# A change to a kernel

A Trainium2 kernel in raw Bass. Each change is traced through the code before it is run; then its result is given, and at the end why.

## The reference

~~~python
import numpy as np
import jax
import jax.numpy as jnp
def _softmax(x, axis=-1):
    return jax.nn.softmax(x, axis=axis)
def _gelu(x):
    return jax.nn.gelu(x, approximate=True)
def _silu(x):
    return jax.nn.silu(x)
def _sigmoid(x):
    return jax.nn.sigmoid(x)
def _layernorm(x, axis=-1, eps=1e-05):
    m = jnp.mean(x, axis=axis, keepdims=True)
    v = jnp.var(x, axis=axis, keepdims=True)
    return (x - m) / jnp.sqrt(v + eps)
def _scatter_add(tgt, idx, src, axis=0):
    return tgt.at[idx].add(src)
def _segment_sum(src, seg, n):
    return jax.ops.segment_sum(src, seg, n)
kernel_name = 'mk_gnn_preln_d2_gnn_r16_e65abf'
def setup_inputs(seed: int=0):
    np.random.seed(seed)
    _w = jnp.asarray
    def _rec_inputs():
        import jax
        import jax.numpy as jnp
        _gk = jax.random.key(seed)
        x = -0.000202 + 1 * jax.random.normal(jax.random.fold_in(_gk, 1), (3125, 128), jnp.float32)
        _s = jax.random.randint(jax.random.fold_in(_gk, 2), (50000,), 0, 3125, jnp.int32)
        _d = jax.random.randint(jax.random.fold_in(_gk, 3), (50000,), 0, 3125, jnp.int32)
        _loop = jnp.arange(3125, dtype=jnp.int32)
        src = jnp.concatenate([_s, _d, _loop])
        dst = jnp.concatenate([_d, _s, _loop])
        _o = jnp.argsort(dst, stable=True)
        src = src[_o]
        dst = dst[_o]
        edge_type_4 = jax.random.randint(jax.random.fold_in(_gk, 14), (103125,), 0, 4, jnp.int32)
        return (x, src, dst, edge_type_4)
    x, src, dst, edge_type_4 = _rec_inputs()
    def _L0_gnn_setup():
        import jax, jax.numpy as jnp
        import numpy as np
        N_NODES = 3125
        N_EDGES = 37500
        IN_DIM = 128
        HOP_NUM = 10
        ALPHA = 0.1
        key = jax.random.key(seed)
        k_h, k_d, k_r, k_src, k_dst = jax.random.split(key, 5)
        h = jax.random.normal(k_h, (N_NODES, IN_DIM), dtype=jnp.float32)
        d = jax.random.uniform(k_d, (N_NODES,), dtype=jnp.float32)
        layer_reg = jax.random.uniform(k_r, (HOP_NUM,), dtype=jnp.float32)
        src = jax.random.randint(k_src, (N_EDGES,), 0, N_NODES, dtype=jnp.int64)
        dst = jax.random.randint(k_dst, (N_EDGES,), 0, N_NODES, dtype=jnp.int64)
        return {'h': h, 'd': d, 'layer_reg': layer_reg, 'src': src, 'dst': dst}
    _L0_gnn_all = _L0_gnn_setup()
    _L0_gnn_in = {k: v for k, v in _L0_gnn_all.items() if k in ('layer_reg',)}
    del _L0_gnn_all
    def _L1_gnn_setup():
        import jax, jax.numpy as jnp
        import numpy as np
        N_NODES = 3125
        N_EDGES = 37500
        DIM = 128
        N_EDGE_TYPES = 4
        N_STEPS = 4
        def _gru_cell(x, h, w_ih, w_hh, b_ih, b_hh):
            gi = x @ w_ih.T + b_ih
            gh = h @ w_hh.T + b_hh
            i_r, i_z, i_n = jnp.split(gi, 3, axis=-1)
            h_r, h_z, h_n = jnp.split(gh, 3, axis=-1)
            r = jax.nn.sigmoid(i_r + h_r)
            z = jax.nn.sigmoid(i_z + h_z)
            n = jnp.tanh(i_n + r * h_n)
            return (1.0 - z) * n + z * h
        def _step(embedding, src, dst, etype, W_msg, b_msg, w_ih, w_hh, b_ih, b_hh):
            n = embedding.shape[0]
            m = (embedding @ W_msg.T + b_msg).reshape(n, N_EDGE_TYPES, DIM)
            q = m[src, etype]
            r = jax.ops.segment_sum(q, dst, num_segments=n)
            return _gru_cell(r, embedding, w_ih, w_hh, b_ih, b_hh)
        key = jax.random.key(seed)
        ks = jax.random.split(key, 9)
        bound = 1.0 / np.sqrt(DIM)
        return {'embedding': jax.random.normal(ks[0], (N_NODES, DIM), dtype=jnp.float32), 'edge_uv': jax.random.randint(ks[1], (2, N_EDGES), 0, N_NODES, dtype=jnp.int64), 'edge_type': jax.random.randint(ks[2], (N_EDGES,), 0, N_EDGE_TYPES, dtype=jnp.int64), 'W_msg': jax.random.uniform(ks[3], (DIM * N_EDGE_TYPES, DIM), jnp.float32, -bound, bound), 'b_msg': jax.random.uniform(ks[4], (DIM * N_EDGE_TYPES,), jnp.float32, -bound, bound), 'w_ih': jax.random.uniform(ks[5], (3 * DIM, DIM), jnp.float32, -bound, bound), 'w_hh': jax.random.uniform(ks[6], (3 * DIM, DIM), jnp.float32, -bound, bound), 'b_ih': jax.random.uniform(ks[7], (3 * DIM,), jnp.float32, -bound, bound), 'b_hh': jax.random.uniform(ks[8], (3 * DIM,), jnp.float32, -bound, bound)}
    _L1_gnn_all = _L1_gnn_setup()
    _L1_gnn_in = {k: v for k, v in _L1_gnn_all.items() if k in ('W_msg', 'b_msg', 'w_ih', 'w_hh', 'b_ih', 'b_hh')}
    del _L1_gnn_all
    return {'x': x, 'src': src, 'dst': dst, 'edge_type_4': edge_type_4, 'L0_gnn_layer_reg': _L0_gnn_in['layer_reg'], 'L1_gnn_W_msg': _L1_gnn_in['W_msg'], 'L1_gnn_b_msg': _L1_gnn_in['b_msg'], 'L1_gnn_w_ih': _L1_gnn_in['w_ih'], 'L1_gnn_w_hh': _L1_gnn_in['w_hh'], 'L1_gnn_b_ih': _L1_gnn_in['b_ih'], 'L1_gnn_b_hh': _L1_gnn_in['b_hh']}
def reference(x, src, dst, edge_type_4, L0_gnn_layer_reg, L1_gnn_W_msg, L1_gnn_b_msg, L1_gnn_w_ih, L1_gnn_w_hh, L1_gnn_b_ih, L1_gnn_b_hh):
    import jax
    import jax.numpy as jnp
    def _L0_gnn_ref(h, d, layer_reg, src, dst):
        import jax, jax.numpy as jnp
        import numpy as np
        N_NODES = 3125
        N_EDGES = 37500
        IN_DIM = 128
        HOP_NUM = 10
        ALPHA = 0.1
        e = d[dst] * d[src]
        feat = h
        for i in range(HOP_NUM):
            msg = feat[src] * e[:, None]
            agg = jax.ops.segment_sum(msg, dst, num_segments=N_NODES)
            feat_p = agg * (1.0 - ALPHA) + ALPHA * h
            r = layer_reg[i]
            feat = feat_p * r + (1.0 - r) * feat
        return feat
    def _L1_gnn_ref(embedding, edge_uv, edge_type, W_msg, b_msg, w_ih, w_hh, b_ih, b_hh):
        import jax, jax.numpy as jnp
        import numpy as np
        N_NODES = 3125
        N_EDGES = 37500
        DIM = 128
        N_EDGE_TYPES = 4
        N_STEPS = 4
        def _gru_cell(x, h, w_ih, w_hh, b_ih, b_hh):
            gi = x @ w_ih.T + b_ih
            gh = h @ w_hh.T + b_hh
            i_r, i_z, i_n = jnp.split(gi, 3, axis=-1)
            h_r, h_z, h_n = jnp.split(gh, 3, axis=-1)
            r = jax.nn.sigmoid(i_r + h_r)
            z = jax.nn.sigmoid(i_z + h_z)
            n = jnp.tanh(i_n + r * h_n)
            return (1.0 - z) * n + z * h
        def _step(embedding, src, dst, etype, W_msg, b_msg, w_ih, w_hh, b_ih, b_hh):
            n = embedding.shape[0]
            m = (embedding @ W_msg.T + b_msg).reshape(n, N_EDGE_TYPES, DIM)
            q = m[src, etype]
            r = jax.ops.segment_sum(q, dst, num_segments=n)
            return _gru_cell(r, embedding, w_ih, w_hh, b_ih, b_hh)
        src, dst = (edge_uv[0], edge_uv[1])
        for _ in range(N_STEPS):
            embedding = _step(embedding, src, dst, edge_type, W_msg, b_msg, w_ih, w_hh, b_ih, b_hh)
        return embedding
    edge_index = jnp.stack([src, dst])
    deg = jnp.maximum(jax.ops.segment_sum(jnp.ones(dst.shape, jnp.float32), dst, num_segments=3125), 1.0)
    deg_isqrt = deg ** (-0.5)
    h = jnp.maximum(_layernorm(x, axis=-1), 0.0)
    x = x + _L0_gnn_ref(h, deg_isqrt, L0_gnn_layer_reg, src, dst)
    h = jnp.maximum(_layernorm(x, axis=-1), 0.0)
    x = x + _L1_gnn_ref(h, edge_index, edge_type_4, L1_gnn_W_msg, L1_gnn_b_msg, L1_gnn_w_ih, L1_gnn_w_hh, L1_gnn_b_ih, L1_gnn_b_hh)
    return x
_drawn_inputs = setup_inputs
def setup_inputs(seed=0):
    import zlib
    import numpy as np
    out = dict(_drawn_inputs(seed))
    spreads = {}
    factors = {}
    for name, (base, spread) in spreads.items():
        noise = np.random.default_rng([zlib.crc32(name.encode()), seed]).standard_normal(out[name].shape)
        drawn = base * np.exp(spread * noise) if base else spread * noise
        out[name] = jnp.asarray(drawn.astype(out[name].dtype))
    for name, factor in factors.items():
        out[name] = (out[name] * factor).astype(out[name].dtype)
    return out
~~~

## The kernel

This version passes the check below. Parts that the changes do not touch are left out, as marked.

~~~python
from contextlib import ExitStack
import concourse.bass as bass
from concourse import mybir
DT = mybir.dt
F32, F16, F8, I32, U8 = DT.float32, DT.float16, DT.float8e4, DT.int32, DT.uint8
ALU = mybir.AluOpType
ACT = mybir.ActivationFunctionType
AX = mybir.AxisListType
ds = bass.ds
N = 3125
E = 103125
F = 128
TILES = 25
Q = N // TILES
CH = 125
NCH = E // CH
ROWS = 75
PER = NCH // ROWS
W = 8
QB = Q + 1
PAD = NCH + W + 7
CA = TILES * TILES
TYPES = 4
HOPS = 10
# ... lines 25 to 32 left out
MAGIC = 12582912.0
# ... lines 34 to 42 left out
LOADS = (TYPES + 1) * DIGITS
BIG = CA * 128
TILE_BYTES = TILES * 128
# ... lines 46 to 58 stand in the diff
    def __call__(self, ins):
        self.k += 1
        ins.then_inc(self.sem, 1)
        self.eng.wait_ge(self.sem, self.base + self.k)
    def loop(self, i, per):
        self.start, self.per = self.base + self.k, per
        self.base, self.k = self.start + i * per, 0
    def done(self, count):
        assert self.k == self.per, (self.k, self.per)
        self.base, self.k = self.start + count * self.per, 0
def build(nc, x, src, dst, edge_type, layer_reg, w_msg, b_msg, w_ih, w_hh, b_ih, b_hh, out):
    scr_mm = nc.dram_tensor("chunk_minmax", (2, NCH), F32).ap()
    scr_win = nc.dram_tensor("windows", (2, QB), I32).ap()
# ... lines 72 to 75 left out
    with ctx:
        def sb(name, shape, dt, where=None):
            return (where or ctx).enter_context(nc.sbuf_tensor(name, shape, dt))
        def sem(name):
            return ctx.enter_context(nc.semaphore(name))
        big1 = sb("big1", [128, BIG], U8)
# ... lines 82 to 100 left out
        scale = sb("scale", [128, HOPS + 1], I32)
# ... lines 102 to 128 left out
        windows = sb("windows_row", [1, 2 * QB], I32)
        flag = sb("flag", [1, 1], I32)
        both0 = sb("both0", [128, 1], F32)
        scrap = sb("scrap", [128, 1], I32)
        ones16 = sb("ones16", [128, 128], F16)
        onesf = sb("onesf", [128, 1], F32)
        hd = sb("hd", [128, TILES, F], F32)
        with ExitStack() as b:
# ... lines 137 to 145 stand in the diff
            iota_pair = sb("iota_pair", [128, KP], F16, b)
            iota_place = sb("iota_place", [128, 128, W], F16, b)
            q_off = sb("q_off", [128, QB], F32, b)
# ... lines 149 to 153 left out
        with ExitStack() as b:
# ... lines 155 to 158 left out
            emb_parts = sb("emb_parts", [128, 2, TILES, Q], F16, b)
            m_full = sb("m_full", [128, 2, 512], F32, b)
        emb = hd[:, :, 0:Q]
        sb("shared_room", [128, 27 * 1024 + 64], U8)
        with ExitStack() as b:
            big2 = sb("big2", [128, BIG], U8, b)
# ... lines 165 to 171 stand in the diff
            edge_e = sb("edge_e", [128, 2, PER * CH], F32, b)
            edge_t = sb("edge_t", [128, PER * CH], F32, b)
            mm = sb("mm", [128, 2, PER], F32, b)
            mmb = sb("mmb", [128, 2, NCH], F32, b)
            chunk = sb("chunk", [128, NCH], F32, b)
            hit = sb("hit", [128, 2, NCH], F32, b)
# ... lines 178 to 197 left out
        with ExitStack() as b:
# ... lines 199 to 201 left out
            tab_f = sb("tab_f", [128, PAD], F32, b)
# ... lines 203 to 207 left out
        ps = ctx.enter_context(nc.psum_tensor("ps", [128, 8, 512], F32))
# ... lines 209 to 214 left out
        s_key, s_tr, s_trc = sem("edge_rows_made"), sem("edge_rows_transposed"), sem("tables_made")
        s_win, s_win_out, s_win_in = sem("windows_made"), sem("windows_stored"), sem("windows_loaded")
        s_wtr, s_wout = sem("weights_transposed"), sem("weights_out")
# ... lines 218 to 224 stand in the diff
        s_iota_g = sem("general_iota_made")
        s_wst_g, s_hot_g, s_hot_used_g = sem("general_window_staged"), sem("general_onehots_made"), sem("general_onehots_used")
        s_xs_n, s_more_g, s_more_used_g = sem("general_extra_staged"), sem("general_extra_made"), sem("general_extra_used")
        s_taken_g, s_digit_g = sem("general_counts_taken"), sem("general_digit_written")
        s_flag, s_flagp, s_flagi = sem("excess_reduced"), sem("excess_summed"), sem("flag_made")
        s_packed = [sem("packed_stored_even"), sem("packed_stored_odd")]
# ... lines 231 to 252 left out
        def _(sp):
# ... lines 254 to 259 left out
            sp.dma_start(mmb[0:QB, :, :], scr_mm.partition_broadcast(QB)).then_inc(s_mm_in, 16)
            sp.wait_ge(s_win, 1)
            with nc.allow_non_contiguous_dma("126 x 2 words"):
                sp.dma_start(scr_win.rearrange("s q -> q s"), win_i[0:QB, :]).then_inc(s_win_out, 16)
            sp.wait_ge(s_win_out, 16)
            sp.dma_start(windows[0:1, :], scr_win.rearrange("(o s) q -> o (s q)", o=1)).then_inc(s_win_in, 16)
            for blk in range(NB):
                sp.wait_ge(s_bytes, 2 + blk + 1)
                sp.dma_start(packed_dram[:, blk, :], packed[:, blk % 2, :]).then_inc(s_packed[blk % 2], 16)
            sp.wait_ge(s_flagi, 1)
            over_any = sp.value_load(flag[0:1, 0:1], min_val=0, max_val=1)
            sp.wait_ge(s_packed[0], 16 + 8 * NB)
            sp.wait_ge(s_packed[1], 16 + 8 * NB)
            sp.dma_start(x_again[0:Q, :, :].rearrange("p c f -> p (c f)"), x_v).then_inc(s_xa, 16)
            with sp.If(over_any < 1):
                for k in range(BLOCKS):
                    sp.wait_ge(s_acc, (HOPS - 1) * TILES + START[k] + SIZES[k])
                    a, z = START[k] * TILE_BYTES, (START[k] + SIZES[k]) * TILE_BYTES
                    sp.dma_start(big1[:, a:z].rearrange("p (b n) -> p b n", b=NB),
                                 packed_dram[:, :, START[k] * TILES * BQ:(START[k] + SIZES[k]) * TILES * BQ]).then_inc(s_pblk[k], 16)
# ... lines 280 to 293 left out
        def _(pool):
            pool.memset(ident[:, :], 0.0).then_inc(s_const, 1)
            pool.wait_ge(s_const, 1)
            pool.affine_select(out=ident[:, :], in_=ident[:, :], compare_op=ALU.not_equal, fill=1.0, base=0,
                               pattern=[[-1, 128]], channel_multiplier=1).then_inc(s_const, 1)
            pool.iota(chunk[:, :], [[1, NCH]], base=0, channel_multiplier=0,
                      allow_small_or_imprecise_dtypes=True).then_inc(s_const, 1)
            pool.iota(q25[:, :], [[TILES - 1, 2]], base=0, channel_multiplier=TILES,
                      allow_small_or_imprecise_dtypes=True).then_inc(s_const, 1)
            pool.iota(iota_pair[:, :], [[1, KP]], base=0, channel_multiplier=0,
                      allow_small_or_imprecise_dtypes=True).then_inc(s_const, 1)
            pool.iota(iota_place[:, :, :], [[1, 128], [0, W]], base=0, channel_multiplier=0,
                      allow_small_or_imprecise_dtypes=True).then_inc(s_const, 1)
            pool.iota(q_off[:, :], [[KQ, QB]], base=0, channel_multiplier=0,
                      allow_small_or_imprecise_dtypes=True).then_inc(s_const, 1)
# ... lines 309 to 314 left out
            def stage(n, q, b, hot, staged):
                lo = pool.value_load(windows[0:1, ds(q, 1)], min_val=0, max_val=NCH)
                pool.wait_ge(hot, W * n + W)
# ... lines 318 to 327 stand in the diff
            pool.wait_ge(s_flagi, 1)
            over_any = pool.value_load(flag[0:1, 0:1], min_val=0, max_val=1)
            with pool.If(over_any < 1):
                share_largest()
            with pool.If(over_any > 0):
# ... lines 333 to 338 stand in the diff
                            stage(QB * load + 2 * i + b, 2 * i + b, b, s_hot_g, s_wst_g)
                    pool.wait_ge(s_digit_g, QB * load + QB + 2)
                    pool.dma_start(digits_dram[ds(load, 1), :, :].rearrange("o p n -> (o p) n"), big1[:, :]).then_inc(s_plane, 16)
                pool.wait_ge(s_plane, 16 * LOADS)
                with pool.Fori(0, HOPS + 1) as u:
                    with pool.Fori(0, TILES) as c:
# ... lines 345 to 358 left out
        def _(act):
# ... lines 360 to 374 left out
            act.activation(wt_g[:, 4 * F:6 * F], ps[:, 5, 0:2 * F], ACT.Copy).then_inc(s_wout, 1)
# ... lines 376 to 379 left out
            act.sem_inc(s_taken, BANKS)
            act.sem_inc(s_bytes, 2)
            act.sem_inc(s_packed[0], 16)
            act.sem_inc(s_packed[1], 16)
            act.sem_inc(s_taken_g, 2)
            act.sem_inc(s_rl, 1)
            act.sem_inc(s_sig, 1)
# ... lines 387 to 390 left out
            def summed(q, register, more_used):
                act.reg_add(register, register, act.value_load(windows[0:1, ds(q + MANY, 1)], min_val=0, max_val=NCH))
# ... lines 393 to 422 stand in the diff
                act.activation(hd[0:Q, c, :], hd[0:Q, c, :], ACT.Relu, bias=to_hd[0:Q, 1, c:c + 1]).then_inc(s_hd, 1)
            act.wait_ge(s_flagi, 1)
            over_any = act.value_load(flag[0:1, 0:1], min_val=0, max_val=1)
            with act.If(over_any > 0):
                act.wait_ge(s_tables, 1)
                with act.Fori(0, LOADS) as load:
                    with act.Fori(0, QB // 2) as i:
                        for b in range(2):
                            n = QB * load + 2 * i + b
                            act.wait_ge(s_hot_used_g, W * n + 2 * W)
                            summed(2 * i + b, extras_g, s_more_used_g)
                            act.wait_ge(s_digit_g, n + 1)
                            act.activation(cnt_i[:, b, :], pairs[b], ACT.Copy).then_inc(s_taken_g, 1)
# ... lines 436 to 438 left out
            for c in range(TILES):
                act.activation(parts0[0:Q, c, 0, :], hd[0:Q, c, :], ACT.Copy, scale=to_hd[0:Q, 1, c:c + 1]).then_inc(s_high0, 1)
            root(3)
            for k in range(BLOCKS):
                act.wait_ge(s_ntr, k + 1)
                act.activation(emb_parts[:, 0, START[k]:START[k] + SIZES[k], :],
                               ps[:, k, 0:SIZES[k] * Q].rearrange("p (c q) -> p c q", q=Q), ACT.Relu, scale=EMB).then_inc(s_eh, 1)
                act.activation(emb[:, START[k]:START[k] + SIZES[k], :],
                               ps[:, k, 0:SIZES[k] * Q].rearrange("p (c q) -> p c q", q=Q), ACT.Relu).then_inc(s_emb, 1)
            def high(s, first, last):
                for a in range(first, last):
                    act.wait_ge(s_mfull, TILES * s + a + 2)
                    act.activation(m_parts[0:Q, a, 0, :], m_full[0:Q, a % 2, :], ACT.Copy).then_inc(s_hi, 1)
            def emb_high(first, n):
                act.activation(emb_parts[:, 0, ds(first, n), :], emb[:, ds(first, n), :], ACT.Copy, scale=EMB).then_inc(s_eh, 1)
            def update(turn, n, bank, meanwhile=None):
                act.activation(r_parts[:, bank, 0, 0:n], ps[:, bank, 0:n], ACT.Copy, scale=r_out).then_inc(s_rt, 1)
                if meanwhile:
                    meanwhile()
                act.wait_ge(s_grz, turn + 1)
                act.activation(gate_r[:, 0:n], ps[:, 2, 0:n], ACT.Sigmoid, bias=bias_rz[:, 0:1], scale=g_scale[:, 1:2]).then_inc(s_sig, 1)
                act.activation(gate_z[:, 0:n], ps[:, 3, 0:n], ACT.Sigmoid, bias=bias_rz[:, 1:2], scale=g_scale[:, 1:2]).then_inc(s_sig, 1)
                act.wait_ge(s_ct, turn + 2)
                act.activation(cand[:, 0:n], gate_r[:, 0:n], ACT.Tanh, bias=bias_ih[:, 2:3], scale=g_scale[:, 1:2]).then_inc(s_tanh, 1)
# ... lines 463 to 488 left out
        def _(pe):
# ... lines 490 to 498 left out
            for j in range(3):
# ... lines 500 to 502 left out
                for k in range(PER):
                    col = k % 6 * ROWS
                    last = pe.transpose(ps[0:CH, j % 2 * 2 + k // 6, col:col + ROWS],
                                        edge_p[0:ROWS, j, k * CH:(k + 1) * CH], ident[0:ROWS, 0:ROWS])
# ... lines 507 to 509 left out
            pe.wait_ge(s_wout, 1)
            extras = pe.alloc_register("extras_seen")
# ... lines 512 to 525 stand in the diff
                        pe.reg_add(extras, extras, 1)
                        pe.wait_ge(s_more, pe.snap(extras))
                        pe.matmul(ps[:, j, 0:KP], hot_place_x[0:CH, :], hot_pair_x[0:CH, :],
                                  start=False, stop=False, skip_group_check=True).then_inc(s_more_used, 1)
            def count_general(n, q, b):
# ... lines 531 to 533 left out
                for w in range(W):
                    pe.wait_ge(s_hot_g, W * n + w + 2 * W + 1)
# ... lines 536 to 541 left out
                with pe.If(many > 0):
                    with pe.Fori(0, many):
                        pe.reg_add(extras_g, extras_g, 1)
                        pe.wait_ge(s_more_g, pe.snap(extras_g))
                        pe.matmul(first, hot_place_x[0:CH, :], hot_pair_g[0:CH, W, 0:512 - PS0],
                                  start=False, stop=False, skip_group_check=True)
                        pe.matmul(second, hot_place_x[0:CH, :], hot_pair_g[0:CH, W, 512 - PS0:CA],
# ... lines 549 to 557 stand in the diff
                    last = pe.matmul(ps[:, 6, c:c + 1], tot_f8[0:Q, c, a, :], ones16[0:Q, 0:1],
                                     start=a == 0, stop=a == TILES - 1, skip_group_check=True)
            last.then_inc(s_deg, 1)
# ... lines 561 to 564 left out
            def tile_sum(turn, rhs, bank):
                pe.wait_ge(s_epi, turn + 1)
                wait_alone(s_ld, 16 * DIGITS * (turn + 1))
# ... lines 568 to 572 left out
            with pe.If(over_any > 0):
# ... lines 574 to 577 left out
                pe.sem_inc(s_sacc, 1)
                pe.sem_inc(s_sacc_m, 1)
# ... lines 580 to 622 left out
            def gates(turn, n, bank, e):
                pe.wait_ge(s_rl, turn + 2)
                pe.wait_ge(s_sig, 2 * turn + 1)
                pe.wait_ge(s_ct, turn + 1)
# ... lines 627 to 638 left out
            with pe.If(over_any > 0):
                with pe.Fori(0, STEPS) as s:
# ... lines 641 to 644 left out
                    with pe.Fori(0, TILES) as c:
                        turn = TILES * s + c
                        pe.wait_ge(s_rl, turn + 1)
                        wait_alone(s_ld_m, 16 * TYPES * DIGITS * (turn + 1))
# ... lines 649 to 657 left out
                        pe.wait_ge(s_epi_m, turn + 1)
# ... lines 659 to 713 left out
        def _(dve):
            steps, steps_g = Chain(dve, s_dve), Chain(dve, s_dve_g)
            def step(ins):
                steps(ins)
            TS, STT, TT = dve.tensor_scalar, dve.scalar_tensor_tensor, dve.tensor_tensor
# ... lines 719 to 723 left out
            def one_over_root(to, n):
                dve.wait_ge(s_sqr, n)
                step(dve.reciprocal(rs[0:Q, 2, :], rs[0:Q, 1, :]))
                step(TT(rs[0:Q, 3, :], rs[0:Q, 2, :], rs[0:Q, 2, :], ALU.mult))
                step(TT(rs[0:Q, 3, :], rs[0:Q, 3, :], rs[0:Q, 0, :], ALU.mult))
                step(TS(rs[0:Q, 3, :], rs[0:Q, 3, :], -0.5, 1.5, ALU.mult, ALU.add))
                step(TT(to, rs[0:Q, 3, :], rs[0:Q, 2, :], ALU.mult))
# ... lines 731 to 737 stand in the diff
            by_chunk = target.rearrange("p (k e) -> p k e", k=PER)
            dve.wait_ge(s_edges[0], 16)
# ... lines 740 to 754 left out
            STT(out=key, in0=within, scalar=float(TILES), in1=key, op0=ALU.mult, op1=ALU.add).then_inc(s_key, 2)
# ... lines 756 to 782 left out
            dve.tensor_copy(win_i[0:QB, 1:2], lohi[0:QB, 2:3]).then_inc(s_win, 1)
# ... lines 784 to 790 left out
            step(STT(out=mbound[:, 0:4], in0=mbound[:, 0:4], scalar=BOUND * 1.001, in1=bias_nat[:, :],
                     op0=ALU.mult, op1=ALU.add))
            dve.tensor_reduce(mbound[:, 5:6], mbound[:, 0:4], AX.X, ALU.max).then_inc(s_bnd, 1)
# ... lines 794 to 800 stand in the diff
            made = dve.alloc_register("extras_made")
            dve.reg_mov(made, 0)
# ... lines 803 to 806 left out
            dve.sem_inc(s_more_used, 1)
            dve.sem_inc(s_more_used_g, 1)
            dve.sem_inc(s_mfull, 1)
            dve.sem_inc(s_mp, 1)
            dve.sem_inc(s_ct, 1)
# ... lines 812 to 823 stand in the diff
                        dve.reg_add(made, made, 1)
                        dve.wait_ge(s_more_used, dve.snap(made))
                        col = nc.s_assert_within(lo + j + W, 0, PAD - 1)
                        TS(win_x[0:CH, 0:1], keys[0:CH, ds(col, 1)], q_off[0:CH, ds(q, 1)], None, ALU.subtract)
                        dve.tensor_copy(win_x[0:CH, 1:3], tab[0:CH, :, ds(col, 1)].rearrange("p j o -> p (j o)"))\
                           .then_inc(s_xs, 1)
                        dve.wait_ge(s_xs, dve.snap(made))
                        TS(hot_place_x[0:CH, :], iota_place[0:CH, :, 0], win_x[0:CH, 1:2], None, ALU.is_equal)
                        TS(hot_pair_x[0:CH, :], iota_pair[0:CH, :], win_x[0:CH, 0:1], win_x[0:CH, 2:3],
# ... lines 833 to 847 stand in the diff
                dve.wait_ge(s_wst_g, n + 1)
                weights = win[0:CH, b, 1, :]
                steps_g(TS(weights, weights, want[0:CH, ds(m, 1)], every[0:CH, ds(m, 1)], ALU.is_equal, ALU.max))
                dve.wait_ge(s_hot_used_g, W * n + 1)
                TT(hot_place[0:CH, b, :, :], iota_place[0:CH, :, :],
                   win_p[0:CH, b:b + 1, :].broadcast_to([CH, 128, W]), ALU.is_equal)
                for w in range(W):
                    dve.wait_ge(s_hot_used_g, W * n + w + 1)
                    TS(hot_pair_g[0:CH, w, :], iota_pair_g[0:CH, :], win[0:CH, b, 0, w:w + 1],
                       win[0:CH, b, 1, w:w + 1], ALU.is_equal, ALU.mult).then_inc(s_hot_g, 1)
                with dve.If(many > 0):
                    lo = dve.value_load(windows[0:1, ds(q, 1)], min_val=0, max_val=NCH - 1)
                    with dve.Fori(0, many) as j:
# ... lines 861 to 864 left out
                        dve.tensor_copy(win_x[0:CH, 1:3], tab[0:CH, :, ds(col, 1)].rearrange("p j o -> p (j o)"))\
                           .then_inc(s_xs_n, 1)
                        dve.wait_ge(s_xs_n, dve.snap(made_g))
                        TS(win_x[0:CH, 2:3], win_x[0:CH, 2:3], want[0:CH, ds(m, 1)], every[0:CH, ds(m, 1)],
                           ALU.is_equal, ALU.max).then_inc(s_xs_g, 1)
                        dve.wait_ge(s_xs_g, dve.snap(made_g))
# ... lines 871 to 891 stand in the diff
                last = dve.bn_stats(stat_x[0:Q, c, :], hd[0:Q, c, :])
            step(last)
# ... lines 894 to 931 left out
            over_any = dve.value_load(flag[0:1, 0:1], min_val=0, max_val=1)
            with dve.If(over_any > 0):
                dve.wait_ge(s_packed[0], 16 + 8 * NB)
                dve.wait_ge(s_packed[1], 16 + 8 * NB)
                step_g, width = steps_g, slice(0, CH)
                step_g(dve.tensor_copy(tab_f[width, :], tab[width, 1, :]))
# ... lines 938 to 943 stand in the diff
                step_g(TS(tab_e[width, 0, :], tab_e[width, 0, :], 127.0, None, ALU.add))
                step_g(TS(tab_e[width, 0, :], tab_e[width, 0, :], 23, None, ALU.logical_shift_left))
                step_g(TS(tab[width, 1, :], tab_e[width, 0, :].bitcast(F32), float(ONE), None, ALU.add))
                for m in range(TYPES + 1):
                    dve.memset(want[:, m:m + 1], ONE + 4.0 ** m)
                    dve.memset(every[:, m:m + 1], float(m == TYPES))
                for d in range(DIGITS):
# ... lines 951 to 957 stand in the diff
                    dve.wait_ge(s_taken_g, n + 3)
                    steps_g(TS(cnt_m[:, :], cnt_i[:, b, :], mask[:, ds(d, 1)], None, ALU.bitwise_and))
                    wait_carrier()
                    steps_g(TS(cnt_8[:, :], cnt_m[:, :], 1.0 / UNIT, None, ALU.mult, saturate=False))
                    steps_g(dve.tensor_copy(big1[:, :].rearrange("p (n q) -> p n q", q=128)[:, :, ds(q, 1)]
                                            .rearrange("p n q -> p (n q)"), cnt_8[:, :].bitcast(U8)))
                    dve.sem_inc(s_digit_g, 1)
# ... lines 965 to 979 left out
                with dve.Fori(0, TILES) as c:
# ... lines 981 to 983 left out
                    dve.sem_inc(s_epi, 1)
# ... lines 985 to 992 left out
            dve.sem_inc(s_tohd, 1)
            def split(step, value, c, parts, power, rest=None):
                at = parts[0:Q, c, :, :] if isinstance(c, int) else parts[0:Q, ds(c, 1), :, :].rearrange("p c h f -> p (c h) f")
# ... lines 996 to 1059 left out
            def unpack(s, k, t):
# ... lines 1061 to 1066 left out
                TS(slots[:, t % 2, 0:n * 4].bitcast(I32).rearrange("p (n b w) -> p n b w", b=NB, w=2),
                   big1[:, first:first + n * 4].bitcast(I32).rearrange("p (b n w) -> p n b w", b=NB, w=2),
                   2 * t, LOWBITS, ALU.logical_shift_right, ALU.bitwise_and).then_inc(s_slot, 1)
            dve.sem_inc(s_slot_free, 2)
            dve.sem_inc(s_ring, RING)
            for c in range(TILES):
                dve.wait_ge(s_high0, c + 1)
                STT(out=parts0[0:Q, c, 1, :], in0=hd[0:Q, c, :], scalar=to_hd[0:Q, 1, c:c + 1], in1=parts0[0:Q, c, 0, :],
                    op0=ALU.mult, op1=ALU.subtract).then_inc(s_parts, 1)
# ... lines 1076 to 1081 left out
            dve.wait_ge(s_packed[0], 16 + 8 * NB)
            dve.wait_ge(s_packed[1], 16 + 8 * NB)
            with dve.If(over_any > 0):
                with dve.Fori(0, HOPS // 2) as i:
                    steps_g.loop(i, 2 * (1 + 6 * TILES))
                    outer = steps_g.base
                    for par, parts in enumerate((parts1, parts0)):
# ... lines 1089 to 1091 left out
                        with dve.Fori(0, TILES) as c:
# ... lines 1093 to 1095 left out
                            dve.sem_inc(s_epi, 1)
# ... lines 1097 to 1103 left out
            with dve.If(over_any < 1):
                def hop(h, par, before):
                    step(TS(coef[0:Q, :], inv_deg[0:Q, :], gain[0:Q, ds(h, 1)], None, ALU.mult))
                    for c in range(TILES):
                        dve.wait_ge(s_acc, before + c + 1)
                        hop_tile(step, ps[0:Q, (par * TILES + c) % RING, :], c, h, (parts1, parts0)[par],
                                 lambda: dve.sem_inc(s_ring, 1)).then_inc(s_parts, 1)
# ... lines 1111 to 1118 left out
                for c in range(TILES):
                    dve.wait_ge(s_acc, TILES * (HOPS - 1) + c + 1)
                    new_features(step, ps[0:Q, (TILES + c) % RING, :], c)
                    dve.sem_inc(s_ring, 1)
# ... lines 1123 to 1128 left out
            dve.sem_inc(s_x2, 1)
            steps = Chain(dve, s_dve_late)
            rsqrt(stats[0:Q, :, 1], EPS, dis[0:Q, :], 3)
            for c in range(TILES):
                TS(normed[0:Q, c, :], x2[0:Q, c, :], stats[0:Q, c, 0:1], dis[0:Q, c:c + 1],
                   ALU.subtract, ALU.mult).then_inc(s_nrm, 1)
            dve.wait_ge(s_x2_out, 16)
            def low(s, a):
                dve.wait_ge(s_hi, TILES * s + a + 1)
                TT(m_parts[0:Q, a, 1, :], m_full[0:Q, a % 2, :], m_parts[0:Q, a, 0, :], ALU.subtract).then_inc(s_mp, 1)
# ... lines 1139 to 1149 left out
            def low_sums(turn, n, bank):
                dve.wait_ge(s_rt, turn + 1)
                STT(out=r_parts[:, bank, 1, 0:n], in0=ps[:, bank, 0:n], scalar=r_out, in1=r_parts[:, bank, 0, 0:n],
                    op0=ALU.mult, op1=ALU.subtract).then_inc(s_rl, 1)
            def update(step, turn, n, e, wide, meanwhile=None):
                dve.wait_ge(s_gn, turn + 1)
                dve.wait_ge(s_sig, 2 * turn + 2)
                step(STT(out=gate_r[:, 0:n], in0=ps[:, 5, 0:n], scalar=bias_hn, in1=gate_r[:, 0:n],
                         op0=ALU.add, op1=ALU.mult))
                TT(gate_r[:, 0:n], ps[:, 4, 0:n], gate_r[:, 0:n], ALU.add).then_inc(s_ct, 1)
                if meanwhile:
                    meanwhile()
                dve.wait_ge(s_tanh, turn + 1)
                step(TT(wide(gate_r), e, wide(cand), ALU.subtract))
                dve.wait_ge(s_sig, 2 * turn + 3)
                step(TT(gate_r[:, 0:n], gate_r[:, 0:n], gate_z[:, 0:n], ALU.mult))
                step(TT(e, wide(cand), wide(gate_r), ALU.add))
            def emb_low(first, n):
                STT(out=emb_parts[:, 1, ds(first, n), :], in0=emb[:, ds(first, n), :], scalar=EMB,
                    in1=emb_parts[:, 0, ds(first, n), :], op0=ALU.mult, op1=ALU.subtract).then_inc(s_el, 1)
# ... lines 1170 to 1172 left out
            with dve.If(over_any > 0):
                steps_g.base, steps_g.k = steps_g.base + steps_g.k, 0
                start = steps_g.base
                with dve.Fori(0, STEPS) as s:
                    messages(s, 0, TILES)
                    with dve.Fori(0, TILES) as c:
# ... lines 1179 to 1183 left out
                        dve.sem_inc(s_epi_m, 1)
                        dve.wait_ge(s_eh, BLOCKS + TILES * s + c + 1)
                        emb_low(c, 1)
            with dve.If(over_any < 1):
# ... lines 1188 to 1190 left out
                with dve.Fori(0, STEPS) as s:
# ... lines 1192 to 1199 left out
                    for k in range(BLOCKS):
# ... lines 1201 to 1216 left out
                        dve.sem_inc(s_emb, 1)
# ... lines 1218 to 1250 left out
~~~

## The check

Each version is built for the chip and then run in the instruction-level simulator with its race detector on. The run must end, and the outputs must be finite and agree with the reference within bounds. A version can fail by a data race, a semaphore race, a deadlock, NaN or inf, wrong values, a read of memory that it has not written, or a refusal by the build. The simulator fills memory that was never written with NaN and refuses most reads of bytes that still belong to an earlier tile.

## Change 1, to the kernel above

~~~diff
--- before.py
+++ after.py
@@ -46,13 +46,18 @@
 LO, MANY, LOWBITS = 0, QB, 0x03030303
 LANES, LANE = 3, 9
 KP = 228
-KQ = 1024
+KQ = 456
+KG = 1024
+NOWHERE = -4096.0
 BQ = 8
 NB = 16
 BLOCK_BYTES = CA * BQ
 BASE_EXPONENT = 117
 TWOS, NIBBLES = 0x33333333, 0x0f0f0f0f
 BANKS = 8
+DEPTH = 4
+WA = 6
+WD = W - WA
 class Chain:
     def __init__(self, eng, sem):
         self.eng, self.sem, self.base, self.k = eng, sem, 0, 0
@@ -137,9 +142,11 @@
             keys = sb("keys", [128, PAD], F32, b)
             tab = sb("tab", [128, 2, PAD], F16, b)
             win = sb("win", [128, 2, 2, W], F32, b)
+            win_key = sb("win_key", [128, DEPTH, W], F16, b)
+            win_pw = sb("win_pw", [128, DEPTH, 2, W], F16, b)
+            win_w = sb("win_w", [128, DEPTH, W], F32, b)
             win_p = sb("win_p", [128, 2, W], F16, b)
             win_x = sb("win_x", [128, 3], F32, b)
-            hot_pair = sb("hot_pair", [128, 2, W, KP], F16, b)
             hot_pair_x = sb("hot_pair_x", [128, KP], F16, b)
             hot_place = sb("hot_place", [128, 2, 128, W], F16, b)
             hot_place_x = sb("hot_place_x", [128, 128], F16, b)
@@ -165,7 +172,12 @@
         with ExitStack() as b:
             words = sb("words", [128, 2, KP, BQ], I32, b)
             packed = sb("packed", [128, 2, BLOCK_BYTES], U8, b)
-            dig = sb("dig", [128, 3, BLOCK_BYTES // 4], I32, b)
+            dig = sb("dig", [128, 2, BLOCK_BYTES // 4], I32, b)
+            hot_pair = sb("hot_pair", [128, DEPTH, W, KP], F16, b)
+            marks = sb("marks", [128, DEPTH, 128, WA], F16, b)
+            weighed = sb("weighed", [128, DEPTH, WA, 128], F16, b)
+            marks_d = sb("marks_d", [128, DEPTH, 128, WD], F16, b)
+            weighed_d = sb("weighed_d", [128, DEPTH, 128, WD], F16, b)
         with ExitStack() as b:
             edge_i = sb("edge_i", [128, 3, PER * CH], I32, b)
             edge_p = sb("edge_p", [128, 3, PER * CH], F32, b)
@@ -218,7 +230,9 @@
         s_bnd, s_bndr = sem("message_bound_made"), sem("message_bound_shared")
         s_sq, s_sqr = sem("variance_made"), sem("root_made")
         s_prep = sem("staging_free")
-        s_wst, s_hot, s_hot_used = sem("window_staged"), sem("onehots_made"), sem("onehots_used")
+        s_wst, s_pairs, s_hot_used = sem("window_staged"), sem("pair_onehots_made"), sem("onehots_used")
+        s_marks, s_weighed = sem("place_onehots_made"), sem("place_onehots_weighed")
+        s_marks_d, s_weighed_d = sem("last_places_made"), sem("last_places_weighed")
         s_xs_g = sem("extra_weighed")
         s_xs, s_more, s_more_used = sem("extra_staged"), sem("extra_made"), sem("extra_used")
         s_taken, s_bytes, s_digits = sem("counts_taken"), sem("lanes_parted"), sem("digits_summed")
@@ -318,10 +332,18 @@
                 pool.tensor_tensor(win[0:CH, b, 0, :], keys[0:CH, ds(lo, W)], q_off[0:CH, ds(q, 1)].broadcast_to([CH, W]), ALU.subtract)
                 pool.tensor_copy(win[0:CH, b, 1, :], tab[0:CH, 1, ds(lo, W)])
                 pool.tensor_copy(win_p[0:CH, b, :], tab[0:CH, 0, ds(lo, W)]).then_inc(staged, 1)
-            with pool.Fori(0, Q // 2) as i:
-                stage(2 * i, 2 * i, 0, s_hot, s_wst)
-                stage(2 * i + 1, 2 * i + 1, 1, s_hot, s_wst)
-            stage(Q - 1, Q - 1, 0, s_hot, s_wst)
+            def stage_window(q, b):
+                lo = pool.value_load(windows[0:1, ds(q, 1)], min_val=0, max_val=NCH)
+                pool.wait_ge(s_hot_used, q + 1)
+                pool.tensor_copy(win_pw[0:CH, b, :, :], tab[0:CH, :, ds(lo, W)])
+                pool.tensor_copy(win_w[0:CH, b, :], tab[0:CH, 1, ds(lo, W)])
+                pool.tensor_tensor(win_key[0:CH, b, :], keys[0:CH, ds(lo, W)], q_off[0:CH, ds(q, 1)].broadcast_to([CH, W]),
+                                   ALU.subtract).then_inc(s_wst, 1)
+            with pool.Fori(0, Q // DEPTH) as i:
+                for j in range(DEPTH):
+                    stage_window(DEPTH * i + j, j)
+            for q in range(Q // DEPTH * DEPTH, Q):
+                stage_window(q, q % DEPTH)
             def share_largest():
                 pool.wait_ge(s_dm, 1)
                 pool.partition_all_reduce(w_all, w_max[:, :], 128, bass.bass_isa.ReduceOp.max).then_inc(s_dmr, 1)
@@ -333,6 +355,9 @@
                 pool.wait_ge(s_tables, 1)
                 pool.iota(iota_pair_g[:, :], [[1, CA + 1]], base=0, channel_multiplier=0,
                           allow_small_or_imprecise_dtypes=True).then_inc(s_iota_g, 1)
+                pool.iota(q_off[:, :], [[KG, QB]], base=0, channel_multiplier=0,
+                          allow_small_or_imprecise_dtypes=True).then_inc(s_iota_g, 1)
+                pool.wait_ge(s_iota_g, 2)
                 with pool.Fori(0, LOADS) as load:
                     with pool.Fori(0, QB // 2) as i:
                         for b in range(2):
@@ -393,30 +418,48 @@
                 act.wait_ge(more_used, act.snap(register))
             def evacuate(blk, b, j):
                 q = BQ * blk + j
-                act.wait_ge(s_hot_used, W * q + 3 * W)
+                act.wait_ge(s_hot_used, q + 1 + DEPTH)
                 summed(q, extras, s_more_used)
+                if j == 0:
+                    act.wait_ge(s_bytes, blk + 1)
                 act.activation(words[:, b, :, j], ps[:, j, 0:KP], ACT.Copy, scale=float(ONE)).then_inc(s_taken, 1)
-            def part_lanes(blk, turn, b, last):
-                act.wait_ge(s_taken, last + 1 + BANKS)
-                act.wait_ge(s_digits, blk + 1)
-                act.wait_ge(s_packed[b], 16 * turn + 16)
+            def part_lane(turn, b, l, last):
+                blk = 2 * turn + b
+                if l == 0:
+                    act.wait_ge(s_taken, last + 1 + BANKS)
+                    act.wait_ge(s_digits, blk + 1)
+                    act.wait_ge(s_packed[b], 16 * turn + 16)
                 lanes = words[:, b, :, :].bitcast(U8).rearrange("p n (q l) -> p (n q) l", l=4)
-                for l in range(LANES):
-                    n = min(LANE, TILES - l * LANE) * TILES * BQ
-                    at = l * LANE * TILES * BQ
-                    ins = act.activation(packed[:, b, at:at + n], lanes[:, 0:n, l], ACT.Copy)
-                ins.then_inc(s_bytes, 1)
-            def block_of(turn, b, n):
+                n = min(LANE, TILES - l * LANE) * TILES * BQ
+                at = l * LANE * TILES * BQ
+                ins = act.activation(packed[:, b, at:at + n], lanes[:, 0:n, l], ACT.Copy)
+                if l == LANES - 1:
+                    ins.then_inc(s_bytes, 1)
+            def weigh(q, b):
+                act.wait_ge(s_marks, q + 1)
+                for w in range(WA):
+                    act.activation(weighed[0:CH, b, w, :], marks[0:CH, b, :, w], ACT.Copy,
+                                   scale=win_w[0:CH, b, w:w + 1]).then_inc(s_weighed, 1)
+            def block_of(turn, b, n, turn_before):
                 blk = 2 * turn + b
-                act.wait_ge(s_bytes, blk + 1)
                 for j in range(n):
-                    evacuate(blk, b, j)
-                part_lanes(blk, turn, b, BQ * blk + n - 1)
+                    weigh(BQ * blk + j, j % DEPTH)
+                    if j >= 2:
+                        evacuate(blk, b, j - 2)
+                    elif turn_before is not None:
+                        evacuate(2 * turn_before + 1 - b, 1 - b, BQ - 2 + j)
+                    if 3 <= j < 3 + LANES and turn_before is not None:
+                        part_lane(turn_before, 1 - b, j - 3, 16 * turn_before + BQ * (1 - b) + BQ - 1)
+            block_of(0, 0, BQ, None)
             with act.Fori(0, NB // 2 - 1) as i:
-                block_of(i, 0, BQ)
-                block_of(i, 1, BQ)
-            block_of(NB // 2 - 1, 0, BQ)
-            block_of(NB // 2 - 1, 1, Q - (NB - 1) * BQ)
+                block_of(i, 1, BQ, i)
+                block_of(i + 1, 0, BQ, i)
+            block_of(NB // 2 - 1, 1, Q - (NB - 1) * BQ, NB // 2 - 1)
+            evacuate(NB - 1, 1, 3)
+            part_lane(NB // 2 - 1, 0, 2, BQ * (NB - 1) - 1)
+            evacuate(NB - 1, 1, 4)
+            for l in range(LANES):
+                part_lane(NB // 2 - 1, 1, l, Q - 1)
             root(1)
             act.wait_ge(s_mean, 1)
             for c in range(TILES):
@@ -512,14 +555,20 @@
             pe.reg_mov(extras, 0)
             extras_g = pe.alloc_register("general_extras_seen")
             pe.reg_mov(extras_g, 0)
-            pe.sem_inc(s_hot_used, 2 * W)
+            pe.sem_inc(s_hot_used, DEPTH)
             pe.sem_inc(s_hot_used_g, W)
             def count(q, b, j):
                 pe.wait_ge(s_taken, q + 1)
+                pe.wait_ge(s_pairs, q + 1)
                 for w in range(W):
-                    pe.wait_ge(s_hot, W * q + w + 2 * W + 1)
-                    pe.matmul(ps[:, j, 0:KP], hot_place[0:CH, b, :, w], hot_pair[0:CH, b, w, :],
-                              start=w == 0, stop=w == W - 1, skip_group_check=True).then_inc(s_hot_used, 1)
+                    if w < WA:
+                        pe.wait_ge(s_weighed, WA * q + w + 1)
+                    elif w == WA:
+                        pe.wait_ge(s_weighed_d, q + 1)
+                    place = weighed[0:CH, b, w, :] if w < WA else weighed_d[0:CH, b, :, w - WA]
+                    last = pe.matmul(ps[:, j, 0:KP], place, hot_pair[0:CH, b, w, :],
+                                     start=w == 0, stop=w == W - 1, skip_group_check=True)
+                last.then_inc(s_hot_used, 1)
                 many = pe.value_load(windows[0:1, ds(q + MANY, 1)], min_val=0, max_val=NCH)
                 with pe.If(many > 0):
                     with pe.Fori(0, many):
@@ -549,9 +598,9 @@
                                   start=False, stop=False, skip_group_check=True).then_inc(s_more_used_g, 1)
             with pe.Fori(0, NB - 1) as i:
                 for j in range(BQ):
-                    count(BQ * i + j, j % 2, j)
+                    count(BQ * i + j, j % DEPTH, j)
             for j in range(Q - (NB - 1) * BQ):
-                count(BQ * (NB - 1) + j, j % 2, j)
+                count(BQ * (NB - 1) + j, j % DEPTH, j)
             pe.wait_ge(s_digits, NB + 2)
             for c in range(TILES):
                 for a in range(TILES):
@@ -731,7 +780,7 @@
             def magnitude(ap, of, by):
                 step(TS(ap, of, by, None, ALU.mult))
                 step(STT(out=ap, in0=ap, scalar=-1.0, in1=ap, op0=ALU.mult, op1=ALU.max))
-            dve.memset(keys[:, :], -1e6)
+            dve.memset(keys[:, :], NOWHERE)
             step(dve.memset(tab[:, :, :], 0.0))
             target, source, kind = (edge_i[0:ROWS, j, :] for j in range(3))
             key, place, weight = (edge_p[0:ROWS, j, :] for j in range(3))
@@ -794,7 +843,6 @@
             dve.wait_ge(s_wtr, 1)
             dve.sem_inc(s_prep, 1)
             dve.sem_inc(s_digits, 2)
-            dve.sem_inc(s_hot, 2 * W)
             dve.sem_inc(s_hot_g, 2 * W)
             dve.sem_inc(s_digit_g, 2)
             dve.wait_ge(s_win_in, 16)
@@ -812,12 +860,17 @@
             def onehots(q, b):
                 many = dve.value_load(windows[0:1, ds(q + MANY, 1)], min_val=0, max_val=NCH)
                 dve.wait_ge(s_wst, q + 1)
-                dve.wait_ge(s_hot_used, W * q + W)
-                TT(hot_place[0:CH, b, :, :], iota_place[0:CH, :, :],
-                   win_p[0:CH, b:b + 1, :].broadcast_to([CH, 128, W]), ALU.is_equal)
-                for w in range(W):
-                    TS(hot_pair[0:CH, b, w, :], iota_pair[0:CH, :], win[0:CH, b, 0, w:w + 1],
-                       win[0:CH, b, 1, w:w + 1], ALU.is_equal, ALU.mult).then_inc(s_hot, 1)
+                dve.wait_ge(s_hot_used, q + 1)
+                TT(marks[0:CH, b, :, :], iota_place[0:CH, :, 0:WA],
+                   win_pw[0:CH, b, 0:1, 0:WA].broadcast_to([CH, 128, WA]), ALU.is_equal).then_inc(s_marks, 1)
+                TT(marks_d[0:CH, b, :, :], iota_place[0:CH, :, WA:W],
+                   win_pw[0:CH, b, 0:1, WA:W].broadcast_to([CH, 128, WD]), ALU.is_equal).then_inc(s_marks_d, 1)
+                TT(hot_pair[0:CH, b, :, :], iota_pair[0:CH, :].rearrange("p (o n) -> p o n", o=1).broadcast_to([CH, W, KP]),
+                   win_key[0:CH, b, :].rearrange("p (w o) -> p w o", o=1).broadcast_to([CH, W, KP]),
+                   ALU.is_equal).then_inc(s_pairs, 1)
+                dve.wait_ge(s_marks_d, q + 1)
+                TT(weighed_d[0:CH, b, :, :], marks_d[0:CH, b, :, :],
+                   win_pw[0:CH, b, 1:2, WA:W].broadcast_to([CH, 128, WD]), ALU.mult).then_inc(s_weighed_d, 1)
                 with dve.If(many > 0):
                     lo = dve.value_load(windows[0:1, ds(q, 1)], min_val=0, max_val=NCH - 1)
                     with dve.Fori(0, many) as j:
@@ -833,15 +886,14 @@
                            ALU.is_equal, ALU.mult).then_inc(s_more, 1)
             def sum_digits(blk, b):
                 dve.wait_ge(s_bytes, blk + 3)
-                x, low, high, lower = packed[:, b, :].bitcast(I32), dig[:, 0, :], dig[:, 1, :], dig[:, 2, :]
-                u16 = [d.bitcast(DT.uint16) for d in (low, high, lower)]
+                x, low, high = packed[:, b, :].bitcast(I32), dig[:, 0, :], dig[:, 1, :]
+                low16, high16 = low.bitcast(DT.uint16), high.bitcast(DT.uint16)
                 TS(low, x, TWOS, None, ALU.bitwise_and)
                 step(TS(high, x, 2, TWOS, ALU.logical_shift_right, ALU.bitwise_and))
-                step(TT(u16[0], u16[0], u16[1], ALU.add))
-                TS(high, low, NIBBLES, None, ALU.bitwise_and)
-                step(TS(lower, low, 4, NIBBLES, ALU.logical_shift_right, ALU.bitwise_and))
-                step(TT(big1[:, :].bitcast(DT.uint16).rearrange("p (n q) -> p n q", q=64)[:, :, ds(4 * blk, 4)],
-                        u16[1].rearrange("p (n q) -> p n q", q=4), u16[2].rearrange("p (n q) -> p n q", q=4), ALU.add))
+                step(TT(low16, low16, high16, ALU.add))
+                step(TS(high16, low16, 1.0 + 1.0 / 16, None, ALU.mult))
+                step(TS(big1[:, :].bitcast(I32).rearrange("p (n q) -> p n q", q=32)[:, :, ds(2 * blk, 2)],
+                        high.rearrange("p (n q) -> p n q", q=2), NIBBLES, None, ALU.bitwise_and))
                 dve.sem_inc(s_digits, 1)
             def onehots_general(n, q, b, m):
                 many = dve.value_load(windows[0:1, ds(q + MANY, 1)], min_val=0, max_val=NCH)
@@ -871,21 +923,19 @@
                         TS(hot_place_x[0:CH, :], iota_place[0:CH, :, 0], win_x[0:CH, 1:2], None, ALU.is_equal)
                         TS(hot_pair_g[0:CH, W, :], iota_pair_g[0:CH, :], win_x[0:CH, 0:1], win_x[0:CH, 2:3],
                            ALU.is_equal, ALU.mult).then_inc(s_more_g, 1)
-            HEAD = BQ // 2
-            for j in range(HEAD):
-                onehots(j, j % 2)
+            for j in range(BQ):
+                onehots(j, j % DEPTH)
             with dve.Fori(0, NB // 2 - 1) as i:
                 steps.loop(i, 8)
                 for b in range(2):
                     for j in range(BQ):
-                        onehots(2 * BQ * i + BQ * b + HEAD + j, j % 2)
-                    sum_digits(2 * i + b, b)
+                        onehots(2 * BQ * i + BQ * (b + 1) + j, j % DEPTH)
+                        if j == BQ - 2:
+                            sum_digits(2 * i + b, b)
             steps.done(NB // 2 - 1)
-            for j in range(BQ):
-                onehots(BQ * (NB - 2) + HEAD + j, j % 2)
+            for q in range(BQ * (NB - 1), Q):
+                onehots(q, q % DEPTH)
             sum_digits(NB - 2, 0)
-            for q in range(BQ * (NB - 1) + HEAD, Q):
-                onehots(q, q % 2)
             dve.wait_ge(s_wout, 1)
             dve.wait_ge(s_x, 16)
             for c in range(TILES):
@@ -938,6 +988,10 @@
                 step_g(TS(tab_e[width, 0, :], tab_f[width, :].bitcast(I32), 23, None, ALU.logical_shift_right))
                 step_g(TS(tab_e[width, 0, :], tab_e[width, 0, :], -float(BASE_EXPONENT), 0.0, ALU.add, ALU.max))
                 step_g(TS(tab_e[width, 1, :], tab_e[width, 0, :], 3, None, ALU.logical_shift_right))
+                step_g(TS(tab_f[width, :], keys[width, :], 1.0 / KQ, MAGIC, ALU.mult, ALU.add))
+                step_g(TS(tab_f[width, :], tab_f[width, :], -MAGIC, None, ALU.add))
+                step_g(STT(out=keys[width, :], in0=tab_f[width, :], scalar=float(KG - KQ), in1=keys[width, :],
+                           op0=ALU.mult, op1=ALU.add))
                 step_g(STT(out=keys[width, :], in0=tab_e[width, 1, :], scalar=float(LANE * TILES), in1=keys[width, :],
                            op0=ALU.mult, op1=ALU.add))
                 step_g(TS(tab_e[width, 0, :], tab_e[width, 0, :], 7, None, ALU.bitwise_and))
@@ -951,7 +1005,7 @@
                     last = dve.memset(mask[:, d:d + 1], 15 << 4 * d)
                 steps_g(last)
                 dve.sem_inc(s_tables, 1)
-                dve.wait_ge(s_iota_g, 1)
+                dve.wait_ge(s_iota_g, 2)
                 dve.sem_inc(s_epi, 1)
                 dve.sem_inc(s_epi_m, 1)
                 def digit(n, q, b, d):
~~~

### Trace

1. Hunks in order.
   - Constants: KQ 1024→456, new KG, NOWHERE, DEPTH=4, WA=6, WD=2.
   - Buffers: `win_key`, `win_pw`, `win_w` are added and `hot_pair` leaves the first stack. `dig` goes 3→2 planes; `hot_pair` [4,8,228], `marks`, `weighed`, `marks_d`, `weighed_d` join the `words`/`packed` stack.
   - Semaphores: `s_hot` is replaced by `s_pairs`, `s_marks`, `s_weighed`, `s_marks_d`, `s_weighed_d`.
   - Pool: `stage_window`, and a second general iota.
   - Act: `weigh`, with `evacuate`/`part_lane` interleaved.
   - PE: `count`, with `s_hot_used` now one per window.
   - DVE: the pad value, `onehots`, `sum_digits`, the issue schedule and the general key rescale.

2. Space. Per partition, `hot_pair` is 4·8·228·2 = 14592 bytes. `marks` and `weighed` are 6144 each, and `marks_d` and `weighed_d` 2048 each. The second stack gains 30976 and drops 625·8/4·4 = 5000, so about +26 KB. The first stack drops 7296 and gains 64+128+128. The sibling `edge_*` stack is released before or overlaid by what follows, with lines left out. `big2` is 80000, `words` 14592, `packed` 10000, `dig` 10000: with the new buffers the stack is 145568. It is allocated after `big1` (80000), and 225568 exceeds about 208 KiB.

3. That total must be checked against the nesting. `edge_i` opens in a new `with ExitStack() as b:` after the `words` stack. Each such `b` closes at its block's end, so stacks are overlaid in address. `ctx` holds `big1` (80000), `hd` (25·128·4 = 12800) and `shared_room` (27·1024+64 = 27712), the last of which covers the earlier stacks only if the later stacks sit after it. `big1` + `hd` + `shared_room` is already 120512, and `big2` stack before the change would be 80000+14592+10000+15000 = 119592, together 240104 > 212992.

4. So step 3's reading disagrees with a passing kernel. BIG = CA·128 with CA = TILES·TILES = 625 gives 80000, and `words` is 2·KP·BQ·4 = 14592. `packed` is 2·5000 = 10000; `dig` was 3·1250·4 = 15000. The old sum of 240104 exceeds even the 224 KiB of physical memory, 229376. Correction to steps 2 and 3. In the diff, `with ExitStack() as b:` directly precedes `words`, and another precedes `edge_i`. So `big2`, the `words` stack and the edge stack are three overlays. The new `words` stack is 14592+10000+10000+14592+6144+6144+2048+2048 = 65568, under the 80000 of `big2`, so peak space does not rise. The first stack shrinks by 6976. Space closes.

6. Does the larger `words` stack now overwrite live edge data? It used to end at 39592. The edge stack, with PER = 11, is 16500+16500+11000+5500+88+6600+3300+6600 = 66088 up to the end of `hit`, so the new names stop inside `hit`. DVE writes `marks` only after `dve.wait_ge(s_win_in, 16)`. That follows `s_win`, whose increment sits on `win_i` at the end of the window search over `mmb`, `chunk` and `hit`. `dve.wait_ge(s_wtr, 1)` also precedes. Act's `weighed` follows `s_marks`. Waits on the edge transposes' own readers are partly left out; nothing printed leaves a reader open.

7. Is the staging of slot q%4 safe? PE adds 4, then one per window, so window k finished gives 5+k. Pool waits `s_hot_used >= q+1`, which means k = q-4. At q=0 it needs 1, at q=60 it needs 61 (window 56), at q=124 it needs 125 (window 120). PE's waits on `s_pairs`, `s_weighed` and `s_weighed_d` cover every reader of `win_key`, `win_w` and `win_pw`. The remaining matmuls of a window are covered by `last.then_inc`: the Trainium skill's TensorE page says matmuls complete in program order. Pool formerly also waited on DVE's `s_hot` seed. The first staging relies, as before, on `windows` being loaded before its `value_load`, and that wait is in left-out lines. `windows` itself follows `s_win`.

8. Is each new slot written under its own name before it is read?
   - `marks` goes DVE→`s_marks`→Act, which also orders `win_w` through DVE's wait on `s_wst`.
   - `weighed` carries 6 increments per window and PE waits `WA*q+w+1`: 1..6 at q=0, 745..750 at q=124.
   - `marks_d` to `weighed_d` is on one engine, and `dve.wait_ge(s_marks_d, q+1)` stands between.
   
   Operand shapes are [CH,128,6], [CH,128,2] and [CH,8,228], with both inputs starting at partition 0. Legal.

9. Does fp16 hold the keys? For q=124 the pad is -4096-56544 = -60640, finite in fp16. The in-window values 0..224 are exact. A neighbour one window up starts at 456, one down ends at -232; rounding cannot bring either into 0..227. Moving the weight from the pair one-hot to the place one-hot leaves each product the same. Closed.

10. Does Act's interleave deadlock? Take blk=1 (q 8..15).
    - Act does weigh 8, evacuate 6, weigh 9, evacuate 7, weigh 10, evacuate 8, weigh 11, evacuate 9 and lane 0 of blk 0, and so on; lane 2 comes after weigh 13 and evacuate 11.
    - DVE reaches `sum_digits(0)` after `onehots(14)`, whose own wait is 15, window 10 done. That needs only weigh 10 and evacuation of window 2.
    - Thus `s_bytes` reaches 3 with marks only up to 13 required.
    - Lane 0 of blk waits `s_digits >= blk+1`, that is sum blk-2, done after `onehots(8(blk-1)+6)`.
    
    No cycle. An extra in window q needs PE to finish q, hence weigh q, after only evacuate q-3. Also free.

11. Last trips. `block_of(7, 1, 5, 7)` weighs 120..124 and evacuates 118..122; lanes 0 and 1 of block 14 run. Then evacuate 123, lane 2, evacuate 124, and the three lanes of block 15, which wait `s_digits >= 16`, sum 13, issued after `onehots(118)`. DVE loop: i=0 begins at 8, i=6 ends at 119, then 120..124. Every window once.

12. Words and packed reuse. Evacuating j=0 of blk waits `s_bytes >= blk+1`, so lanes of blk-2 are done. `packed` reuse waits on the digit sum and on the store's `16*turn+16`. PSUM bank j is rewritten only at `s_taken >= q+1`, after q-8 is evacuated. All close.

13. Does the new digit sum give the same bytes? Each nibble of `low16` is at most 6. Multiplying by 1.0625 gives low16 + low16/16, with a fraction at most 6/16, so truncation and nearest rounding agree; the value is below 2^24. The nibbles become n0+n1, n1+n2, n2+n3, n3, each at most 12, with no carry; the mask keeps n0+n1 and n2+n3. The destination is 2 words per 128 bytes at word 2·blk, equal to the former four u16 at 4·blk. Four `step` calls per sum still total 8 for `steps.loop(i, 8)`.

14. General branch. key/456 has a fraction at most about 0.498, so the MAGIC rounding recovers q and adds 568·q, giving spacing 1024. The pad becomes -4096-9·568, still negative. `tab_f` is overwritten only after its exponent has been read under a step. `q_off` is rewritten after `s_tables`, and DVE waits for 2. Closed.

15. Weighing. No fault follows from the printed lines. The riskiest new access is Act's write of `weighed` into a recycled slot inside former edge bytes. It is closed by `act.wait_ge(s_marks, q + 1)` behind DVE's `s_hot_used` and `s_win_in` waits. The residual risk is the left-out waits before Pool's first staging. The forecast is a pass.

Verdict before the run: it passes the check (chance of passing: 80 in 100).

### Result

The version passed the check. It also gave the right result on a Trainium2 chip.

## Why change 1 passed

A near version produced NaN or inf:

~~~text
NonfiniteError: win_key has 28500 nonfinite elements, 12.5%
~~~

From that version to this one:

~~~diff
--- before.py
+++ after.py
@@ -47,5 +47,7 @@
 LANES, LANE = 3, 9
 KP = 228
-KQ = 1024
+KQ = 456
+KG = 1024
+NOWHERE = -4096.0
 BQ = 8
 NB = 16
@@ -354,4 +356,7 @@
                 pool.iota(iota_pair_g[:, :], [[1, CA + 1]], base=0, channel_multiplier=0,
                           allow_small_or_imprecise_dtypes=True).then_inc(s_iota_g, 1)
+                pool.iota(q_off[:, :], [[KG, QB]], base=0, channel_multiplier=0,
+                          allow_small_or_imprecise_dtypes=True).then_inc(s_iota_g, 1)
+                pool.wait_ge(s_iota_g, 2)
                 with pool.Fori(0, LOADS) as load:
                     with pool.Fori(0, QB // 2) as i:
@@ -776,5 +781,5 @@
                 step(TS(ap, of, by, None, ALU.mult))
                 step(STT(out=ap, in0=ap, scalar=-1.0, in1=ap, op0=ALU.mult, op1=ALU.max))
-            dve.memset(keys[:, :], -1e6)
+            dve.memset(keys[:, :], NOWHERE)
             step(dve.memset(tab[:, :, :], 0.0))
             target, source, kind = (edge_i[0:ROWS, j, :] for j in range(3))
@@ -984,4 +989,8 @@
                 step_g(TS(tab_e[width, 0, :], tab_e[width, 0, :], -float(BASE_EXPONENT), 0.0, ALU.add, ALU.max))
                 step_g(TS(tab_e[width, 1, :], tab_e[width, 0, :], 3, None, ALU.logical_shift_right))
+                step_g(TS(tab_f[width, :], keys[width, :], 1.0 / KQ, MAGIC, ALU.mult, ALU.add))
+                step_g(TS(tab_f[width, :], tab_f[width, :], -MAGIC, None, ALU.add))
+                step_g(STT(out=keys[width, :], in0=tab_f[width, :], scalar=float(KG - KQ), in1=keys[width, :],
+                           op0=ALU.mult, op1=ALU.add))
                 step_g(STT(out=keys[width, :], in0=tab_e[width, 1, :], scalar=float(LANE * TILES), in1=keys[width, :],
                            op0=ALU.mult, op1=ALU.add))
@@ -997,5 +1006,5 @@
                 steps_g(last)
                 dve.sem_inc(s_tables, 1)
-                dve.wait_ge(s_iota_g, 1)
+                dve.wait_ge(s_iota_g, 2)
                 dve.sem_inc(s_epi, 1)
                 dve.sem_inc(s_epi_m, 1)
~~~

The easiest place to break was the new `win_key`, an F16 tile. Pool writes it as `keys` minus `q_off`, where the general path's `win` stays F32. Every value staged must lie within fp16's largest finite number, 65504, a property of the format.

Two lines keep that: `KQ = 456` and `dve.memset(keys[:, :], NOWHERE)` with `NOWHERE = -4096.0`. The worst pad, in window 124, becomes -4096 - 456·124 = -60640, finite. Real pairs in 0..224 stay exact, and a neighbouring window starts at 456 or ends at -232, outside the range of `iota_pair`.

The near version filled pads with -1e6 and kept `KQ = 1024`, so any staged pad overflowed to -inf. The message names `win_key` with 28500 elements, 12.5 %. That fits the broadcast read [CH, W, KP] = 125·8·228 = 228000: an eighth is one of eight window columns on all 125 partitions. It is likely a pad column past the last chunk; the message names no window.

Both constants matter: -4096 with a stride of 1024 would reach -131072 at window 124 (not run). The larger stride is restored as `KG` for the general path by rescaling `keys` and remaking `q_off`.

The trace in hindsight. The forecast was right. Step 9 decided it: it computed -60640 and called it finite, which is exactly what the near version lacked. Steps 2 and 3 are false. Step 2 says "the stack is 145568" and step 3 "together 240104 > 212992"; `big2` has its own stack, so the `words` stack is 65568 bytes, below the 80000 of `big2`. Step 4 corrects both. The recounts in steps 7, 10, 11, 13 and 14 hold. Steps 6 and 7 left doubts on unprinted waits, about the edge rows' readers and Pool's first staging; the simulator pass settles them for the checker, and the chip run gave the right result.

To carry over. When a staging tile is narrowed to fp16, compute the extreme of every value written into it, padding minus the largest window offset included, against 65504.
